# A change to a kernel

A Trainium2 kernel in raw Bass. Each change is traced through the code before it is run; then its result is given, and at the end why.

## The inputs

From the reference program:

~~~python
kernel_name = 'mk_adj_resnorm_d4_adj_r2_d1a7bd'
~~~

The reference program's inputs, by name, type and shape:

~~~text
x: float32 [8, 1024, 128]
adj: float32 [8, 1024, 1024]
L0_gnn_W: float32 [128, 256]
L0_gnn_b: float32 [128]
L1_gnn_U: float32 [128, 128]
L2_gnn_W_self_w: float32 [128, 128]
L2_gnn_W_self_b: float32 [128]
L2_gnn_W_nb_w: float32 [128, 128]
L2_gnn_W_nb_b: float32 [128]
L2_gnn_A1_w: float32 [256, 128]
L2_gnn_A1_b: float32 [128]
L2_gnn_A2_w: float32 [128, 1]
L2_gnn_A2_b: float32 [1]
L3_gnn_W: float32 [256, 128]
L3_gnn_b: float32 [128]
~~~

## The kernel

This version passes the check below. Parts that the changes do not touch are left out, as marked.

~~~python
from contextlib import ExitStack
import concourse.bass as bass
from concourse import mybir
F32 = mybir.dt.float32
U32 = mybir.dt.uint32
I32 = mybir.dt.int32
U16 = mybir.dt.uint16
ALU = mybir.AluOpType
ACT = mybir.ActivationFunctionType
AX = mybir.AxisListType
P = 128
S = 8
RING = 4
EMPTY = -3.0e38
IS_EMPTY = -2.9e38
SCORE_OFF = -1.0e30
EPS = 1e-5
class Chain:
    def __init__(self, eng, sem, base):
        self.eng, self.sem, self.base, self.n = eng, sem, base, 0
    def step(self, ins):
        self.n += 1
        ins.then_inc(self.sem, 1)
        self.eng.wait_ge(self.sem, self.base + self.n)
def gnn_stack(nc, x, adj, w0, b0, u1, ws, bs, wn, bn, a1, ab1, a2, ab2, w3, b3, out):
    B, N, D = x.shape
    T = N // P
    H = N // 512
    LOGN = N.bit_length() - 1
    t2_dram = nc.dram_tensor("t2_dram", (N, 2 * D), F32, kind="Internal").ap()
    q3_dram = nc.dram_tensor("q3_dram", (N, D), F32, kind="Internal").ap()
    rec_dram = nc.dram_tensor("rec_dram", (N, 3 * D), F32, kind="Internal").ap()
    ctx = ExitStack()
    with ctx:
        def sb(name, shape, dt=F32):
            return ctx.enter_context(nc.sbuf_tensor(name, shape, dt))
        ident = sb("ident", [P, P])
        ones = sb("ones", [P, P])
# ... lines 39 to 55 left out
        a2_row = sb("a2_row", [P, D])
# ... lines 57 to 59 left out
        ab2_col = sb("ab2_col", [P, 1])
# ... lines 61 to 69 left out
        q3 = t2[:, :, 0:D]
        hmean = sb("hmean", [P, D])
# ... lines 72 to 83 left out
        nnz = sb("nnz", [P, T])
        rounds_i = sb("rounds_i", [P, T], I32)
# ... lines 86 to 88 left out
        lonely = sb("lonely", [P, 2 * T])
        attended = sb("attended", [P, 2 * T])
        floor = sb("floor", [P, 2 * T])
        vals = sb("vals", [P, T * N])
        cols = sb("cols", [P, T * N], U16)
        top_vals = sb("top_vals", [P, S])
        top_cols = sb("top_cols", [P, S], U16)
        rec = sb("rec", [P, T * 3 * D])
        xc = sb("xc", [P, T * D])
        xe = sb("xe", [P, T * D])
        pre3 = sb("pre3", [P, T * D])
        idx = sb("idx", [P, RING, S], U32)
        ring = sb("ring", [P, RING, S * 2 * D])
        z = sb("z", [P, S, D])
        zs = sb("zs", [P, 2, S * D])
        score = sb("score", [P, 2, S])
        off = sb("off", [P, S])
        e = sb("e", [P, 2, S])
        mx = sb("mx", [P, 1])
        negm = sb("negm", [P, 2])
        rescale = sb("rescale", [P, 2])
        esum = sb("esum", [P, 2])
        total = sb("total", [P, 1])
        part = sb("part", [P, D])
        acc = sb("acc", [P, D])
        rtot = sb("rtot", [P, 1])
        psA = ctx.enter_context(nc.psum_tensor("psA", [P, N], F32))
        psB = ctx.enter_context(nc.psum_tensor("psB", [P, N], F32))
        psC = ctx.enter_context(nc.psum_tensor("psC", [P, N], F32))
        psS = ctx.enter_context(nc.psum_tensor("psS", [P, 512], F32))
        psG = ctx.enter_context(nc.psum_tensor("psG", [P, 2 * D], F32))
# ... lines 120 to 122 left out
        names = """const_mem const_pool weights w0T_ps w0T x_in adj_in x0T_ps x0T sn_ps snT rowsum act_steps
            l0_ps mvd_ready sdd_ready mvp_ready sdp_ready x1_ready diag_ready key_ps hot_ready hot_used order_ps
            orderT order2_ps perm_ready col_ps mask_ready mask_used aggT agg_ps l1_ps x2_ready x2T_ps x2T hT_ps hT
            hself_ps hself_read hnb_ps p_ps q_ps hnb_ready mean_ps t2_ready t2_stored rec_stored rec_in rows_in
            listed dve_steps dve_pair dve_row dve_list dve_attend dve_fold dve_pool dve_max dve_tile idx_ready
            ring_free shift_ready exp_done scaled folded sum_ready x3_ready x3T_ps x3T l3_ps q3_ready q3_stored
            out_ready out_stored""".split()
        s = {n: ctx.enter_context(nc.semaphore(n)) for n in names}
        filled = [ctx.enter_context(nc.semaphore(f"filled{i}")) for i in range(RING)]
        settled = {e: ctx.enter_context(nc.semaphore(f"settled_{n}")) for n, e in
# ... lines 133 to 138 left out
        rec_v = rec_dram.rearrange("(t p) d -> p t d", p=P)
        def tiled(ap, w=D):
            return ap.rearrange("p (t d) -> p t d", d=w)
        def tile(ap, t, w=D):
            return ap[:, t * w:(t + 1) * w]
        def tile_dyn(ap, t, w=D, at=0, n=None):
            return ap[:, bass.ds(t * w + at, n or w)]
        def over_d(ap, n):
            return ap.unsqueeze(2).to_broadcast([P, n, D])
        def over_n(ap, n):
            return ap.unsqueeze(1).to_broadcast([P, n, D])
        def table(eng, b, t):
            return eng.value_load(cum[0:1, bass.ds((b & 1) * (T + 1) + t, 1)] if not isinstance(b, int) or
                                  not isinstance(t, int) else cum[0:1, (b % 2) * (T + 1) + t:(b % 2) * (T + 1) + t + 1],
                                  min_val=0, max_val=B * N)
        def settle(eng):
            eng.sem_inc(settled[eng], 1)
        def slots_at(eng, t, r, first):
            return nc.s_assert_within(eng.snap(t * N + (r - first) * S), 0, T * N - S,
                                      skip_runtime_bounds_check_because="a tile has at most N / S rounds")
        block = ctx.enter_context(nc.Block())
        @block.sync
        def _(sp):
            def load(n):
                sp.dma_start(tiled(xa[:, :]), x_v[n]).then_inc(s["x_in"], 16)
                sp.dma_start(tiled(edges[:, :], N), adj_v[n]).then_inc(s["adj_in"], 16)
            def store_tables(n):
                sp.wait_ge(s["t2_ready"], n + 1)
                settle(sp)
                sp.dma_start(t2_v, t2[:, :, :]).then_inc(s["t2_stored"], 16)
                for i, src in enumerate((pre2, xb, xa)):
                    sp.dma_start(rec_v[:, :, i * D:(i + 1) * D], tiled(src[:, :])).then_inc(s["rec_stored"], 16)
            load(0)
            weights = [(w0_sb[:, :], w0), (u1_sb[:, :], u1), (ws_sb[:, :], ws), (wn_sb[:, :], wn),
                       (a1_sb[:, :, :], a1.rearrange("(h k) d -> k h d", h=2)),
                       (w3_sb[:, :, :], w3.rearrange("(h k) d -> k h d", h=2)),
                       (bs_col[:, :], bs.unsqueeze(1)), (bn_col[:, :], bn.unsqueeze(1)),
                       (ab2_col[:, :], ab2.partition_broadcast(P))]
            weights += [(row[:, :], v.partition_broadcast(P)) for row, v in
                        ((b0_row, b0), (bs_row, bs), (bn_row, bn), (ab1_row, ab1), (b3_row, b3),
                         (a2_row, a2.rearrange("k o -> (k o)")))]
            assert len(weights) == WEIGHTS
            for dst, src in weights:
                sp.dma_start(dst, src).then_inc(s["weights"], 16)
            store_tables(0)
            with sp.Fori(1, B) as n:
                sp.wait_ge(s["rec_stored"], 48 * n)
                settle(sp)
                sp.wait_ge(s["listed"], T * n)
                settle(sp)
                load(n)
                store_tables(n)
        @block.gpsimd
        def _(pool):
            nc.gpsimd.memset(ident[:, :], 0.0).then_inc(s["const_pool"], 1)
# ... lines 194 to 196 left out
            nc.gpsimd.iota(node[:, :, 0], [[P, T]], base=0, channel_multiplier=1,
                           allow_small_or_imprecise_dtypes=True).then_inc(s["const_pool"], 1)
            nc.gpsimd.iota(position[:, :], [[1, N]], base=0, channel_multiplier=0,
                           allow_small_or_imprecise_dtypes=True).then_inc(s["const_pool"], 1)
            def index(ap):
                return bass.IndirectOffsetOnAxis(ap=ap, axis=0)
            def gather(b, t0, t1, src, width, before, per_tile=None):
                with pool.Fori(t0, t1) as t:
                    if per_tile:
                        per_tile(t)
                    first, end = table(pool, b, t), table(pool, b, t + 1)
                    with pool.Fori(first, end) as r:
                        at = slots_at(pool, t, r, first)
                        g = pool.snap(r + before)
                        pool.wait_ge(s["ring_free"], g + 1)
                        settle(pool)
                        for slot in range(RING):
                            with pool.If((g & (RING - 1)) == slot):
                                nc.gpsimd.tensor_copy(idx[:, slot, :], cols[:, bass.ds(at, S)]
                                                      ).then_inc(s["idx_ready"], 1)
                                pool.wait_ge(s["idx_ready"], g + 1)
                                settle(pool)
                                for k in range(S):
                                    nc.gpsimd.indirect_dma_start(
                                        out=ring[:, slot, k * width:(k + 1) * width], out_offset=None, in_=src,
                                        in_offset=index(idx[:, slot, k:k + 1])).then_inc(filled[slot], 16)
            def sorted_rows(n):
                pool.wait_ge(s["x2_ready"], n + 1)
                pool.wait_ge(s["perm_ready"], n + 1)
                settle(pool)
                for t in range(T):
                    nc.gpsimd.indirect_dma_start(out=tile(edges, t, N), out_offset=None, in_=adj_rows,
                                                 in_offset=index(abs_next[:, t:t + 1])).then_inc(s["rows_in"], 16)
            def write_out(b):
                pool.wait_ge(s["out_ready"], b + 1)
                settle(pool)
                for t in range(T):
                    nc.gpsimd.indirect_dma_start(out=out_rows, out_offset=index(perm_abs[:, t:t + 1]),
                                                 in_=tile(xe, t), in_offset=None).then_inc(s["out_stored"], 16)
            def graph(b, dense):
                pool.wait_ge(s["t2_stored"], 16 * (b + 1))
                pool.wait_ge(s["rec_stored"], 48 * (b + 1))
                settle(pool)
                for t in range(T):
                    nc.gpsimd.indirect_dma_start(out=tile(rec, t, 3 * D), out_offset=None, in_=rec_dram,
                                                 in_offset=index(perm_next[:, t:t + 1])).then_inc(s["rec_in"], 16)
                start, finish = table(pool, b, 0), table(pool, b, T)
                def wait_listed(t):
                    pool.wait_ge(s["listed"], T * b + t + 1)
                    settle(pool)
                gather(b, 0, 1, t2_dram, 2 * D, start, wait_listed)
                with pool.If(b > 0) if not isinstance(b, int) else ExitStack():
                    write_out(b - 1)
                gather(b, 1, T, t2_dram, 2 * D, start, wait_listed)
                if dense:
                    sorted_rows(b + 1)
                pool.wait_ge(s["q3_ready"], b + 1)
                settle(pool)
                for t in range(T):
                    nc.gpsimd.indirect_dma_start(out=q3_dram, out_offset=index(perm[:, t:t + 1]), in_=q3[:, t, :],
                                                 in_offset=None).then_inc(s["q3_stored"], 16)
                pool.wait_ge(s["q3_stored"], 16 * T * (b + 1))
                settle(pool)
                gather(b, 0, T, q3_dram, D, finish)
# ... lines 261 to 267 left out
        def _(act):
            def copy(dst, src):
                return nc.scalar.activation(dst, src, ACT.Copy)
            def deviation(ready, done, n):
                act.wait_ge(s[ready], n + 1)
                nc.scalar.activation(sd[:, :], mv[:, :, 1], ACT.Sqrt, bias=eps[:, :]).then_inc(s[done], 1)
            def dense0(n):
# ... lines 275 to 281 left out
                act.sem_inc(s["rowsum"], 1)
                act.wait_ge(s["sn_ps"], n + 1)
                copy(aT[:, :], psB[:, :]).then_inc(s["snT"], 1)
            def dense1(n):
                deviation("mvd_ready", "sdd_ready", 2 * n)
            def dense2(n):
                act.wait_ge(s["order_ps"], n + 1)
                copy(nT[0:2, :], psA[0:2, :]).then_inc(s["orderT"], 1)
            def dense3(n):
                act.wait_ge(s["agg_ps"], n + 1)
                copy(aT[:, :], psB[:, :]).then_inc(s["aggT"], 1)
            def dense4(n):
                deviation("mvd_ready", "sdd_ready", 2 * n + 1)
            def tables(n):
                act.wait_ge(s["x2T_ps"], n + 1)
                copy(xT[:, :], psA[:, :]).then_inc(s["x2T"], 1)
                act.wait_ge(s["hT_ps"], n + 1)
                nc.scalar.activation(aT[:, :], psB[:, :], ACT.Identity, bias=bs_col[:, :])
                nc.scalar.activation(nT[:, :], psC[:, :], ACT.Identity, bias=bn_col[:, :]).then_inc(s["hT"], 1)
            def attend(b, t0, t1):
                start = table(act, b, 0)
                with act.Fori(table(act, b, t0), table(act, b, t1)) as r:
                    g = act.snap(r + start)
                    new = bass.ds(r & 1, 1)
                    old = bass.ds(1 - (r & 1), 1)
                    act.wait_ge(s["shift_ready"], r + 1)
                    act.wait_ge(s["folded"], r + 1)
                    nc.scalar.activation(rescale[:, new], negm[:, old], ACT.Exp, scale=-1.0, bias=negm[:, new])
                    nc.scalar.activation(e[:, new, :], score[:, new, :], ACT.Exp, bias=negm[:, new],
                                         accum_out=esum[:, new]).then_inc(s["exp_done"], 1)
                    act.wait_ge(s["exp_done"], r + 1)
                    act.wait_ge(s["sum_ready"], r + 1)
                    for k in range(S):
                        last = nc.scalar.activation(
                            zs[:, new, k * D:(k + 1) * D].rearrange("p o d -> p (o d)"),
                            ring[:, bass.ds(g & (RING - 1), 1), k * 2 * D:k * 2 * D + D].rearrange("p o d -> p (o d)"),
                            ACT.Copy, scale=e[:, new, k:k + 1].rearrange("p o k -> p (o k)"))
                    last.then_inc(s["scaled"], 1)
                    act.wait_ge(s["scaled"], r + 1)
                    act.sem_inc(s["ring_free"], 1)
            def graph(b, dense):
                act.wait_ge(s["perm_ready"], b + 1)
                settle(act)
                attend(b, 0, 1)
                for i, part_of in enumerate((dense0, dense1, dense2, dense3, dense4)):
                    if dense:
                        part_of(b + 1)
                        settle(act)
                        attend(b, i + 1, i + 2)
                attend(b, 6 if dense else 1, T)
                deviation("mvp_ready", "sdp_ready", 2 * b)
                act.wait_ge(s["x3T_ps"], b + 1)
                copy(xT[:, :], psA[:, :]).then_inc(s["x3T"], 1)
                if dense:
                    tables(b + 1)
                deviation("mvp_ready", "sdp_ready", 2 * b + 1)
            act.wait_ge(s["w0T_ps"], 1)
            copy(w0T[:, :, :].rearrange("p h d -> p (h d)"), psA[:, 0:2 * D]).then_inc(s["w0T"], 1)
            act.wait_ge(s["const_mem"], 1)
            for part_of in (dense0, dense1, dense2, dense3, dense4, tables):
                part_of(0)
# ... lines 343 to 346 left out
        def _(dve):
# ... lines 348 to 358 left out
            dve.sem_inc(s["ring_free"], RING)
            dve.sem_inc(s["folded"], 2)
            dve.sem_inc(s["sum_ready"], 2)
            def norm(c, ready, done, n, src, dst):
                for t in range(T):
                    last = v.bn_stats(stats[:, t, :], tile(src, t))
                c.step(last)
                settle(dve)
                for t in range(T):
                    last = v.bn_aggr(mv[:, t, :], stats[:, t, :])
                last.then_inc(s[ready], 1)
                dve.wait_ge(s[ready], n + 1)
                dve.wait_ge(s[done], n + 1)
                c.step(v.reciprocal(rstd[:, :], sd[:, :]))
                for t in range(T):
                    last = v.tensor_scalar(tile(dst, t), tile(src, t), mv[:, t, 0:1], rstd[:, t:t + 1],
                                           ALU.subtract, ALU.mult)
                return last
            def chain(n, at):
                return Chain(dve, s["dve_steps"], n * DENSE_STEPS[-1] + DENSE_STEPS[at])
# ... lines 379 to 400 left out
            def dense2(n):
# ... lines 402 to 418 left out
                v.tensor_scalar(lonely[:, flags], nnz[:, :], 0.0, None, ALU.is_equal)
                v.tensor_scalar(attended[:, flags], nnz[:, :], 0.0, None, ALU.is_gt)
                v.tensor_scalar(floor[:, flags], nnz[:, :], float(N), EMPTY, ALU.is_ge, ALU.mult)
                c.step(v.tensor_scalar(rounds_i[:, :], nnz[:, :], 1.0, S - 1.0, ALU.max, ALU.add))
                c.step(v.tensor_scalar(rounds_i[:, :], rounds_i[:, :], 3, None, ALU.logical_shift_right))
                c.step(v.tensor_copy(rounds_f[:, :], rounds_i[:, :]))
                c.step(v.tensor_copy(cum_f[:, 0:1], cum_f[:, T:T + 1]))
                c.step(v.tensor_tensor_scan(cum_f[:, 1:T + 1], rounds_f[:, :], zeros[:, :], cum_f[:, 0:1],
                                            ALU.add, ALU.add))
                v.tensor_copy(cum[:, bass.ds(odd * (T + 1), T + 1)], cum_f[:, :]).then_inc(s["perm_ready"], 1)
                dve.wait_ge(s["perm_ready"], n + 1)
                dve.wait_ge(s["hot_used"], T * (n + 1))
                settle(dve)
# ... lines 432 to 448 left out
            def tables(n):
                dve.wait_ge(s["hself_ps"], n + 1)
                v.tensor_tensor(tiled(xb[:, :]), tiled(psA[:, :]), over_n(bs_row[:, :], T), ALU.add
                                ).then_inc(s["hself_read"], 1)
                dve.wait_ge(s["hnb_ps"], n + 1)
                v.tensor_tensor(t2[:, :, 0:D], tiled(psB[:, :]), over_n(bn_row[:, :], T), ALU.add
                                ).then_inc(s["hnb_ready"], 1)
                dve.wait_ge(s["p_ps"], n + 1)
                v.tensor_tensor(tiled(pre2[:, :]), tiled(psC[:, :]), over_n(ab1_row[:, :], T), ALU.add)
                dve.wait_ge(s["q_ps"], n + 1)
                v.tensor_copy(t2[:, :, D:2 * D], tiled(psA[:, :])).then_inc(s["t2_ready"], 1)
                dve.wait_ge(s["mean_ps"], n + 1)
                v.tensor_copy(hmean[:, :], ps_mean)
            def list_edges(n, t):
                tc = Chain(dve, s["dve_row"], (n * T + t) * 2)
                row = mask[:, 1, :]
                tc.step(v.tensor_scalar(mask[:, 0, :], tile_dyn(edges, t, N), 0.0, EMPTY, ALU.is_equal, ALU.mult))
                tc.step(v.tensor_tensor(row, tile_dyn(edges, t, N), mask[:, 0, :], ALU.add))
                settle(dve)
                first, end = table(dve, n, t), table(dve, n, t + 1)
                with dve.Fori(first, end) as r:
                    at = slots_at(dve, t, r, first)
                    lc = Chain(dve, s["dve_list"], r * 3)
                    lc.step(v.max(top_vals[:, :], row))
                    settle(dve)
                    lc.step(v.max_index(top_cols[:, :], top_vals[:, :], row))
                    v.tensor_copy(vals[:, bass.ds(at, S)], top_vals[:, :])
                    v.tensor_copy(cols[:, bass.ds(at, S)], top_cols[:, :])
                    lc.step(v.match_replace(row, top_vals[:, :], row, EMPTY))
                    settle(dve)
                dve.sem_inc(s["listed"], 1)
            def wait_filled(g):
                for slot in range(RING):
                    with dve.If((g & (RING - 1)) == slot):
                        dve.wait_ge(filled[slot], ((g >> 2) + 1) * (S * 16))
                        settle(dve)
            def fold(r):
                par = bass.ds(r & 1, 1)
                dve.wait_ge(s["exp_done"], r + 1)
                dve.wait_ge(s["sum_ready"], r + 3)
                v.scalar_tensor_tensor(total[:, :], total[:, :], rescale[:, par], esum[:, par], ALU.mult, ALU.add)
                v.scalar_tensor_tensor(acc[:, :], acc[:, :], rescale[:, par],
                                       psG[:, bass.ds((r & 1) * D, D)], ALU.mult, ALU.add).then_inc(s["dve_fold"], 1)
                dve.wait_ge(s["dve_fold"], r + 1)
                dve.sem_inc(s["folded"], 1)
            def attend(b, t0, t1):
                start = table(dve, b, 0)
                with dve.Fori(t0, t1) as t:
                    tc = Chain(dve, s["dve_tile"], (b * T + t) * 7)
                    first, end = table(dve, b, t), table(dve, b, t + 1)
                    v.memset(acc[:, :], 0.0)
                    v.memset(negm[:, :], -EMPTY)
                    tc.step(v.memset(total[:, :], 0.0))
                    settle(dve)
                    with dve.Fori(first, end) as r:
                        rc = Chain(dve, s["dve_attend"], r * 5)
                        at = slots_at(dve, t, r, first)
                        g = dve.snap(r + start)
                        new, old = bass.ds(r & 1, 1), bass.ds(1 - (r & 1), 1)
                        rows = ring[:, bass.ds(g & (RING - 1), 1), :].rearrange("p o (k d) -> p (o k) d", d=2 * D)
                        sc = score[:, new, :].rearrange("p o k -> p (o k)")
                        wait_filled(g)
                        rc.step(v.tensor_tensor(z[:, :, :], rows[:, :, D:2 * D],
                                                over_n(tile_dyn(rec, t, 3 * D, 0, D), S), ALU.add))
                        rc.step(v.scalar_tensor_tensor(z[:, :, :], z[:, :, :], 0.0, over_n(a2_row[:, :], S),
                                                       ALU.max, ALU.mult))
                        v.tensor_scalar(off[:, :], vals[:, bass.ds(at, S)], IS_EMPTY, SCORE_OFF, ALU.is_lt, ALU.mult)
                        rc.step(v.tensor_reduce(sc, z[:, :, :], AX.X, ALU.add))
                        rc.step(v.scalar_tensor_tensor(sc, sc, ab2_col[:, :], off[:, :], ALU.add, ALU.add))
                        settle(dve)
                        rc.step(v.reduce_max(mx[:, :], sc, AX.X))
                        settle(dve)
                        with dve.If(r > first):
                            fold(r - 1)
                        v.tensor_scalar(negm[:, new], mx[:, :], -1.0, negm[:, old], ALU.mult, ALU.min
                                        ).then_inc(s["shift_ready"], 1)
                        dve.wait_ge(s["shift_ready"], r + 1)
                        settle(dve)
                    fold(end - 1)
                    one = bass.ds((b & 1 if not isinstance(b, int) else b % 2) * T + t, 1)
                    tc.step(v.reciprocal(rtot[:, :], total[:, :]))
                    tc.step(v.tensor_tensor(rtot[:, :], rtot[:, :], attended[:, one], ALU.mult))
                    tc.step(v.tensor_scalar(acc[:, :], acc[:, :], rtot[:, :], None, ALU.mult))
                    tc.step(v.scalar_tensor_tensor(acc[:, :], hmean[:, :], lonely[:, one], acc[:, :],
                                                   ALU.mult, ALU.add))
                    tc.step(v.tensor_tensor(acc[:, :], acc[:, :], tile_dyn(rec, t, 3 * D, D, D), ALU.add))
                    tc.step(v.scalar_tensor_tensor(tile_dyn(xc, t), acc[:, :], 0.0,
                                                   tile_dyn(rec, t, 3 * D, 2 * D, D), ALU.max, ALU.add))
                    settle(dve)
            def pool_pairs(b, t0, t1, dense):
                finish = table(dve, b, T)
                with dve.Fori(t0, t1) as t:
                    tc = Chain(dve, s["dve_pool"], (b * T + t) * 2)
                    first, end = table(dve, b, t), table(dve, b, t + 1)
                    one = bass.ds((b & 1 if not isinstance(b, int) else b % 2) * T + t, 1)
                    tc.step(v.tensor_scalar(acc[:, :], ones[:, :], 0.0, floor[:, one], ALU.mult, ALU.add))
                    settle(dve)
                    with dve.Fori(first, end) as r:
                        rc = Chain(dve, s["dve_max"], r * 4)
                        at = slots_at(dve, t, r, first)
                        g = dve.snap(r + finish)
                        rows = ring[:, bass.ds(g & (RING - 1), 1), 0:S * D].rearrange("p o (k d) -> p (o k) d", d=D)
                        wait_filled(g)
                        v.scalar_tensor_tensor(off[:, :], vals[:, bass.ds(at, S)], IS_EMPTY, vals[:, bass.ds(at, S)],
                                               ALU.is_gt, ALU.mult)
                        rc.step(v.tensor_tensor(z[:, :, :], rows, over_n(tile_dyn(pre3, t), S), ALU.add))
                        dve.sem_inc(s["ring_free"], 1)
                        rc.step(v.scalar_tensor_tensor(z[:, :, :], z[:, :, :], 0.0, over_d(off[:, :], S),
                                                       ALU.max, ALU.mult))
                        rc.step(v.tensor_reduce(part[:, :], z[:, :, :].rearrange("p k d -> p d k"), AX.X, ALU.max))
                        rc.step(v.tensor_tensor(acc[:, :], acc[:, :], part[:, :], ALU.max))
                        settle(dve)
                    tc.step(v.tensor_tensor(tile_dyn(xc, t), acc[:, :], tile_dyn(xe, t), ALU.add))
                    if dense:
                        list_edges(b + 1, t)
                    else:
                        settle(dve)
            def graph(b, dense):
                dve.wait_ge(s["rec_in"], 16 * T * (b + 1))
                settle(dve)
                attend(b, 0, 1)
                for i, part_of in enumerate((dense0, dense1, dense2, dense3, dense4)):
                    if dense:
                        part_of(b + 1)
                        settle(dve)
                    if i == 0:
                        attend(b, 1, 2)
                        with dve.If(b > 0) if not isinstance(b, int) else ExitStack():
                            dve.wait_ge(s["out_stored"], 16 * T * b)
                            settle(dve)
                        v.tensor_copy(perm[:, :], perm_next[:, :])
                        v.tensor_copy(perm_abs[:, :], abs_next[:, :])
                    elif dense:
                        attend(b, i + 1, i + 2)
                attend(b, 6 if dense else 2, T)
                c = Chain(dve, s["dve_pair"], b * PAIR_STEPS)
                norm(c, "mvp_ready", "sdp_ready", 2 * b, xc, xe).then_inc(s["x3_ready"], 1)
                dve.wait_ge(s["x3_ready"], b + 1)
                dve.wait_ge(s["l3_ps"], b + 1)
                v.tensor_copy(q3, tiled(psC[:, :]))
                v.tensor_tensor(tiled(pre3[:, :]), tiled(psB[:, :]), over_n(b3_row[:, :], T), ALU.add
                                ).then_inc(s["q3_ready"], 1)
                dve.wait_ge(s["q3_ready"], b + 1)
                if dense:
                    dve.wait_ge(s["rows_in"], 16 * T * (b + 2))
                settle(dve)
                pool_pairs(b, 0, 1, dense)
                if dense:
                    tables(b + 1)
                pool_pairs(b, 1, T, dense)
                norm(c, "mvp_ready", "sdp_ready", 2 * b + 1, xc, xe).then_inc(s["out_ready"], 1)
                assert c.n == PAIR_STEPS, c.n
            for part_of in (dense0, dense1, dense2, dense3, dense4, tables):
                part_of(0)
            dve.wait_ge(s["rows_in"], 16 * T)
# ... lines 604 to 610 left out
        def _(pe):
            def mm(dst, lhsT, rhs, start=True, stop=True):
                return nc.tensor.matmul(dst, lhsT, rhs, start=start, stop=stop)
            def transpose_states(src):
                for t in range(T):
                    last = nc.tensor.transpose(tile(psA, t), tile(src, t), ident[:, :])
                return last
            def rows(dst, srcT, w):
                for t in range(T):
                    last = mm(tile(dst, t), srcT[:, t * P:(t + 1) * P], w)
                return last
# ... lines 622 to 630 left out
            def dense1(n):
# ... lines 632 to 634 left out
                pe.wait_ge(s["snT"], n + 1)
                rows(psC, aT, w0T[:, 1, :]).then_inc(s["l0_ps"], 1)
                pe.wait_ge(s["diag_ready"], n + 1)
                for h in range(H):
# ... lines 639 to 669 left out
            def dense4(n):
                pe.wait_ge(s["aggT"], n + 1)
                rows(psC, aT, u1_sb[:, :]).then_inc(s["l1_ps"], 1)
            def tables(n):
                pe.wait_ge(s["x2_ready"], n + 1)
                transpose_states(xa).then_inc(s["x2T_ps"], 1)
                pe.wait_ge(s["x2T"], n + 1)
                for dst, w in ((psB, ws_sb), (psC, wn_sb)):
                    for h in range(H):
                        last = mm(dst[:, h * 512:(h + 1) * 512], w[:, :], xT[:, h * 512:(h + 1) * 512])
                last.then_inc(s["hT_ps"], 1)
                rows(psA, xT, ws_sb[:, :]).then_inc(s["hself_ps"], 1)
                pe.wait_ge(s["hT"], n + 1)
                rows(psB, xT, wn_sb[:, :]).then_inc(s["hnb_ps"], 1)
                rows(psC, aT, a1_sb[:, 0, :]).then_inc(s["p_ps"], 1)
                pe.wait_ge(s["hself_read"], n + 1)
                rows(psA, nT, a1_sb[:, 1, :]).then_inc(s["q_ps"], 1)
                pe.wait_ge(s["hnb_ready"], n + 1)
                for t in range(T):
                    last = mm(ps_mean, mean_w[:, :], t2[:, t, 0:D], t == 0, t == T - 1)
                last.then_inc(s["mean_ps"], 1)
            def attend(b, t0, t1):
                with pe.Fori(table(pe, b, t0), table(pe, b, t1)) as r:
                    pe.wait_ge(s["scaled"], r + 1)
                    for k in range(S):
                        last = mm(psG[:, bass.ds((r & 1) * D, D)], ident[:, :],
                                  zs[:, bass.ds(r & 1, 1), k * D:(k + 1) * D].rearrange("p o d -> p (o d)"),
                                  k == 0, k == S - 1)
                    last.then_inc(s["sum_ready"], 1)
            def graph(b, dense):
                pe.wait_ge(s["perm_ready"], b + 1)
                settle(pe)
                attend(b, 0, 1)
                for i, part_of in enumerate((dense0, dense1, dense2, dense3, dense4)):
                    if dense:
                        part_of(b + 1)
                        attend(b, i + 1, i + 2)
                attend(b, 6 if dense else 1, T)
                pe.wait_ge(s["x3_ready"], b + 1)
                transpose_states(xe).then_inc(s["x3T_ps"], 1)
                pe.wait_ge(s["x3T"], b + 1)
                rows(psB, xT, w3_sb[:, 0, :])
                rows(psC, xT, w3_sb[:, 1, :]).then_inc(s["l3_ps"], 1)
                if dense:
                    pe.wait_ge(s["q3_ready"], b + 1)
                    tables(b + 1)
            pe.wait_ge(s["weights"], 16 * WEIGHTS)
            pe.wait_ge(s["const_pool"], 4)
# ... lines 718 to 726 left out
            graph(B - 1, False)
WEIGHTS = 15
DENSE_STEPS = (0, 9, 16, 31, 36)
PAIR_STEPS = 4
_INS = ['x', 'adj', 'L0_gnn_W', 'L0_gnn_b', 'L1_gnn_U', 'L2_gnn_W_self_w', 'L2_gnn_W_self_b', 'L2_gnn_W_nb_w',
        'L2_gnn_W_nb_b', 'L2_gnn_A1_w', 'L2_gnn_A1_b', 'L2_gnn_A2_w', 'L2_gnn_A2_b', 'L3_gnn_W', 'L3_gnn_b']
def kernel(**inputs):
    import numpy as _np
    import concourse.bacc as _bacc
    from concourse import mybir as _mybir
    from concourse.bass_utils import run_bass_kernel_spmd as _run
    nc = _bacc.Bacc("TRN2", target_bir_lowering=False, num_devices=1)
    arrays, args = {}, []
    for name in _INS:
        a = _np.ascontiguousarray(inputs[name])
        arrays[f"in_{name}_dram"] = a
        args.append(nc.dram_tensor(f"in_{name}_dram", a.shape, _mybir.dt.from_np(a.dtype), kind="ExternalInput").ap())
    shape = inputs['x'].shape
    args.append(nc.dram_tensor("out_0_dram", shape, _mybir.dt.float32, kind="ExternalOutput").ap())
    gnn_stack(nc, *args)
    r = _run(nc, [arrays], core_ids=[0])
    return r.results[0]["out_0_dram"]
~~~

## The check

Each version is built for the chip and then run in the instruction-level simulator with its race detector on. The run must end, and the outputs must be finite and agree with the reference within bounds. A version can fail by a data race, a semaphore race, a deadlock, NaN or inf, wrong values, a read of memory that it has not written, or a refusal by the build. The simulator fills memory that was never written with NaN and refuses most reads of bytes that still belong to an earlier tile.

## Change 1, to the kernel above

~~~diff
--- before.py
+++ after.py
@@ -108,10 +108,9 @@
         negm = sb("negm", [P, 2])
         rescale = sb("rescale", [P, 2])
         esum = sb("esum", [P, 2])
-        total = sb("total", [P, 1])
+        total = sb("total", [P, T])
         part = sb("part", [P, D])
-        acc = sb("acc", [P, D])
-        rtot = sb("rtot", [P, 1])
+        rtot = sb("rtot", [P, T])
         psA = ctx.enter_context(nc.psum_tensor("psA", [P, N], F32))
         psB = ctx.enter_context(nc.psum_tensor("psB", [P, N], F32))
         psC = ctx.enter_context(nc.psum_tensor("psC", [P, N], F32))
@@ -124,9 +123,9 @@
             l0_ps mvd_ready sdd_ready mvp_ready sdp_ready x1_ready diag_ready key_ps hot_ready hot_used order_ps
             orderT order2_ps perm_ready col_ps mask_ready mask_used aggT agg_ps l1_ps x2_ready x2T_ps x2T hT_ps hT
             hself_ps hself_read hnb_ps p_ps q_ps hnb_ready mean_ps t2_ready t2_stored rec_stored rec_in rows_in
-            listed dve_steps dve_pair dve_row dve_list dve_attend dve_fold dve_pool dve_max dve_tile idx_ready
-            ring_free shift_ready exp_done scaled folded sum_ready x3_ready x3T_ps x3T l3_ps q3_ready q3_stored
-            out_ready out_stored""".split()
+            listed dve_steps dve_pair dve_row dve_list dve_attend dve_max idx_ready
+            ring_free shift_ready exp_done scaled folded sum_ready x3_ready x3T_ps x3T l3_ps q3_ready pre3_ready q3_stored
+            out_ready out_stored landed""".split()
         s = {n: ctx.enter_context(nc.semaphore(n)) for n in names}
         filled = [ctx.enter_context(nc.semaphore(f"filled{i}")) for i in range(RING)]
         settled = {e: ctx.enter_context(nc.semaphore(f"settled_{n}")) for n, e in
@@ -181,13 +180,31 @@
             for dst, src in weights:
                 sp.dma_start(dst, src).then_inc(s["weights"], 16)
             store_tables(0)
-            with sp.Fori(1, B) as n:
-                sp.wait_ge(s["rec_stored"], 48 * n)
+            def relay(b, t0, t1, before):
+                with sp.Fori(table(sp, b, t0), table(sp, b, t1)) as r:
+                    g = sp.snap(r + before)
+                    for slot in range(RING):
+                        with sp.If((g & (RING - 1)) == slot):
+                            sp.wait_ge(filled[slot], ((g >> 2) + 1) * (S * 16))
+                            sp.sem_inc(s["landed"], 1)
+            def graph(b, dense):
+                sp.wait_ge(s["perm_ready"], b + 1)
                 settle(sp)
-                sp.wait_ge(s["listed"], T * n)
-                settle(sp)
-                load(n)
-                store_tables(n)
+                if dense:
+                    sp.wait_ge(s["rec_stored"], 48 * (b + 1))
+                    settle(sp)
+                    sp.wait_ge(s["listed"], T * (b + 1))
+                    settle(sp)
+                    load(b + 1)
+                start, finish = table(sp, b, 0), table(sp, b, T)
+                relay(b, 0, T, start)
+                relay(b, 0, 1, finish)
+                if dense:
+                    store_tables(b + 1)
+                relay(b, 1, T, finish)
+            with sp.Fori(0, B - 1) as b:
+                graph(b, True)
+            graph(B - 1, False)
         @block.gpsimd
         def _(pool):
             nc.gpsimd.memset(ident[:, :], 0.0).then_inc(s["const_pool"], 1)
@@ -316,8 +333,9 @@
                             zs[:, new, k * D:(k + 1) * D].rearrange("p o d -> p (o d)"),
                             ring[:, bass.ds(g & (RING - 1), 1), k * 2 * D:k * 2 * D + D].rearrange("p o d -> p (o d)"),
                             ACT.Copy, scale=e[:, new, k:k + 1].rearrange("p o k -> p (o k)"))
-                    last.then_inc(s["scaled"], 1)
-                    act.wait_ge(s["scaled"], r + 1)
+                        if k % (S // 2) == S // 2 - 1:
+                            last.then_inc(s["scaled"], 1)
+                    act.wait_ge(s["scaled"], 2 * r + 2)
                     act.sem_inc(s["ring_free"], 1)
             def graph(b, dense):
                 act.wait_ge(s["perm_ready"], b + 1)
@@ -419,7 +437,7 @@
                 v.tensor_scalar(lonely[:, flags], nnz[:, :], 0.0, None, ALU.is_equal)
                 v.tensor_scalar(attended[:, flags], nnz[:, :], 0.0, None, ALU.is_gt)
                 v.tensor_scalar(floor[:, flags], nnz[:, :], float(N), EMPTY, ALU.is_ge, ALU.mult)
-                c.step(v.tensor_scalar(rounds_i[:, :], nnz[:, :], 1.0, S - 1.0, ALU.max, ALU.add))
+                c.step(v.tensor_scalar(rounds_i[:, :], nnz[:, :], S + 1.0, S - 1.0, ALU.max, ALU.add))
                 c.step(v.tensor_scalar(rounds_i[:, :], rounds_i[:, :], 3, None, ALU.logical_shift_right))
                 c.step(v.tensor_copy(rounds_f[:, :], rounds_i[:, :]))
                 c.step(v.tensor_copy(cum_f[:, 0:1], cum_f[:, T:T + 1]))
@@ -466,106 +484,94 @@
                 tc.step(v.tensor_tensor(row, tile_dyn(edges, t, N), mask[:, 0, :], ALU.add))
                 settle(dve)
                 first, end = table(dve, n, t), table(dve, n, t + 1)
-                with dve.Fori(first, end) as r:
+                def take(r, lc):
                     at = slots_at(dve, t, r, first)
-                    lc = Chain(dve, s["dve_list"], r * 3)
+                    settle(dve)
                     lc.step(v.max(top_vals[:, :], row))
                     settle(dve)
                     lc.step(v.max_index(top_cols[:, :], top_vals[:, :], row))
-                    v.tensor_copy(vals[:, bass.ds(at, S)], top_vals[:, :])
-                    v.tensor_copy(cols[:, bass.ds(at, S)], top_cols[:, :])
+                    v.scalar_tensor_tensor(vals[:, bass.ds(at, S)], top_vals[:, :], IS_EMPTY, top_vals[:, :],
+                                           ALU.is_gt, ALU.mult)
+                    return v.tensor_copy(cols[:, bass.ds(at, S)], top_cols[:, :])
+                take(first, Chain(dve, s["dve_list"], first * 3)).then_inc(s["dve_list"], 1)
+                with dve.Fori(first + 1, end) as r:
+                    lc = Chain(dve, s["dve_list"], r * 3)
                     lc.step(v.match_replace(row, top_vals[:, :], row, EMPTY))
-                    settle(dve)
+                    take(r, lc)
                 dve.sem_inc(s["listed"], 1)
-            def wait_filled(g):
-                for slot in range(RING):
-                    with dve.If((g & (RING - 1)) == slot):
-                        dve.wait_ge(filled[slot], ((g >> 2) + 1) * (S * 16))
-                        settle(dve)
-            def fold(r):
+            def fold(t, r):
                 par = bass.ds(r & 1, 1)
                 dve.wait_ge(s["exp_done"], r + 1)
+                v.scalar_tensor_tensor(total[:, bass.ds(t, 1)], total[:, bass.ds(t, 1)], rescale[:, par],
+                                       esum[:, par], ALU.mult, ALU.add)
                 dve.wait_ge(s["sum_ready"], r + 3)
-                v.scalar_tensor_tensor(total[:, :], total[:, :], rescale[:, par], esum[:, par], ALU.mult, ALU.add)
-                v.scalar_tensor_tensor(acc[:, :], acc[:, :], rescale[:, par],
-                                       psG[:, bass.ds((r & 1) * D, D)], ALU.mult, ALU.add).then_inc(s["dve_fold"], 1)
-                dve.wait_ge(s["dve_fold"], r + 1)
-                dve.sem_inc(s["folded"], 1)
+                v.scalar_tensor_tensor(tile_dyn(xc, t), tile_dyn(xc, t), rescale[:, par],
+                                       psG[:, bass.ds((r & 1) * D, D)], ALU.mult, ALU.add
+                                       ).then_inc(s["folded"], 1)
+            def scores(b, t, r, first, start, last_tile):
+                rc = Chain(dve, s["dve_attend"], r * 5)
+                at = slots_at(dve, t, r, first)
+                g = dve.snap(r + start)
+                new, old = bass.ds(r & 1, 1), bass.ds(1 - (r & 1), 1)
+                rows = ring[:, bass.ds(g & (RING - 1), 1), :].rearrange("p o (k d) -> p (o k) d", d=2 * D)
+                sc = score[:, new, :].rearrange("p o k -> p (o k)")
+                v.tensor_scalar(off[:, :], vals[:, bass.ds(at, S)], 0.0, SCORE_OFF, ALU.is_equal, ALU.mult)
+                dve.wait_ge(s["landed"], g + 1)
+                rc.step(v.tensor_tensor(z[:, :, :], rows[:, :, D:2 * D],
+                                        over_n(tile_dyn(rec, t, 3 * D, 0, D), S), ALU.add))
+                rc.step(v.scalar_tensor_tensor(z[:, :, :], z[:, :, :], 0.0, over_n(a2_row[:, :], S),
+                                               ALU.max, ALU.mult))
+                settle(dve)
+                rc.step(v.tensor_reduce(sc, z[:, :, :], AX.X, ALU.add))
+                rc.step(v.scalar_tensor_tensor(sc, sc, ab2_col[:, :], off[:, :], ALU.add, ALU.add))
+                settle(dve)
+                v.reduce_max(mx[:, :], sc, AX.X)
+                if last_tile is not None:
+                    fold(last_tile, r - 1)
+                if r is first:
+                    rc.step(v.memset(negm[:, :], -EMPTY))
+                else:
+                    dve.wait_ge(s["folded"], r + 2)
+                v.tensor_scalar(negm[:, new], mx[:, :], -1.0, negm[:, old], ALU.mult, ALU.min
+                                ).then_inc(s["shift_ready"], 1)
             def attend(b, t0, t1):
                 start = table(dve, b, 0)
-                with dve.Fori(t0, t1) as t:
-                    tc = Chain(dve, s["dve_tile"], (b * T + t) * 7)
+                def one_tile(t, last_tile):
                     first, end = table(dve, b, t), table(dve, b, t + 1)
-                    v.memset(acc[:, :], 0.0)
-                    v.memset(negm[:, :], -EMPTY)
-                    tc.step(v.memset(total[:, :], 0.0))
-                    settle(dve)
-                    with dve.Fori(first, end) as r:
-                        rc = Chain(dve, s["dve_attend"], r * 5)
-                        at = slots_at(dve, t, r, first)
-                        g = dve.snap(r + start)
-                        new, old = bass.ds(r & 1, 1), bass.ds(1 - (r & 1), 1)
-                        rows = ring[:, bass.ds(g & (RING - 1), 1), :].rearrange("p o (k d) -> p (o k) d", d=2 * D)
-                        sc = score[:, new, :].rearrange("p o k -> p (o k)")
-                        wait_filled(g)
-                        rc.step(v.tensor_tensor(z[:, :, :], rows[:, :, D:2 * D],
-                                                over_n(tile_dyn(rec, t, 3 * D, 0, D), S), ALU.add))
-                        rc.step(v.scalar_tensor_tensor(z[:, :, :], z[:, :, :], 0.0, over_n(a2_row[:, :], S),
-                                                       ALU.max, ALU.mult))
-                        v.tensor_scalar(off[:, :], vals[:, bass.ds(at, S)], IS_EMPTY, SCORE_OFF, ALU.is_lt, ALU.mult)
-                        rc.step(v.tensor_reduce(sc, z[:, :, :], AX.X, ALU.add))
-                        rc.step(v.scalar_tensor_tensor(sc, sc, ab2_col[:, :], off[:, :], ALU.add, ALU.add))
-                        settle(dve)
-                        rc.step(v.reduce_max(mx[:, :], sc, AX.X))
-                        settle(dve)
-                        with dve.If(r > first):
-                            fold(r - 1)
-                        v.tensor_scalar(negm[:, new], mx[:, :], -1.0, negm[:, old], ALU.mult, ALU.min
-                                        ).then_inc(s["shift_ready"], 1)
-                        dve.wait_ge(s["shift_ready"], r + 1)
-                        settle(dve)
-                    fold(end - 1)
-                    one = bass.ds((b & 1 if not isinstance(b, int) else b % 2) * T + t, 1)
-                    tc.step(v.reciprocal(rtot[:, :], total[:, :]))
-                    tc.step(v.tensor_tensor(rtot[:, :], rtot[:, :], attended[:, one], ALU.mult))
-                    tc.step(v.tensor_scalar(acc[:, :], acc[:, :], rtot[:, :], None, ALU.mult))
-                    tc.step(v.scalar_tensor_tensor(acc[:, :], hmean[:, :], lonely[:, one], acc[:, :],
-                                                   ALU.mult, ALU.add))
-                    tc.step(v.tensor_tensor(acc[:, :], acc[:, :], tile_dyn(rec, t, 3 * D, D, D), ALU.add))
-                    tc.step(v.scalar_tensor_tensor(tile_dyn(xc, t), acc[:, :], 0.0,
-                                                   tile_dyn(rec, t, 3 * D, 2 * D, D), ALU.max, ALU.add))
-                    settle(dve)
+                    scores(b, t, first, first, start, last_tile)
+                    with dve.Fori(first + 1, end) as r:
+                        scores(b, t, r, first, start, t)
+                if t0 == 0:
+                    one_tile(0, None)
+                else:
+                    with dve.Fori(t0, t1) as t:
+                        one_tile(t, t - 1)
             def pool_pairs(b, t0, t1, dense):
                 finish = table(dve, b, T)
                 with dve.Fori(t0, t1) as t:
-                    tc = Chain(dve, s["dve_pool"], (b * T + t) * 2)
                     first, end = table(dve, b, t), table(dve, b, t + 1)
-                    one = bass.ds((b & 1 if not isinstance(b, int) else b % 2) * T + t, 1)
-                    tc.step(v.tensor_scalar(acc[:, :], ones[:, :], 0.0, floor[:, one], ALU.mult, ALU.add))
-                    settle(dve)
                     with dve.Fori(first, end) as r:
-                        rc = Chain(dve, s["dve_max"], r * 4)
+                        rc = Chain(dve, s["dve_max"], r * 3)
                         at = slots_at(dve, t, r, first)
                         g = dve.snap(r + finish)
                         rows = ring[:, bass.ds(g & (RING - 1), 1), 0:S * D].rearrange("p o (k d) -> p (o k) d", d=D)
-                        wait_filled(g)
-                        v.scalar_tensor_tensor(off[:, :], vals[:, bass.ds(at, S)], IS_EMPTY, vals[:, bass.ds(at, S)],
-                                               ALU.is_gt, ALU.mult)
+                        dve.wait_ge(s["landed"], g + 1)
                         rc.step(v.tensor_tensor(z[:, :, :], rows, over_n(tile_dyn(pre3, t), S), ALU.add))
                         dve.sem_inc(s["ring_free"], 1)
-                        rc.step(v.scalar_tensor_tensor(z[:, :, :], z[:, :, :], 0.0, over_d(off[:, :], S),
-                                                       ALU.max, ALU.mult))
+                        rc.step(v.scalar_tensor_tensor(z[:, :, :], z[:, :, :], 0.0,
+                                                       over_d(vals[:, bass.ds(at, S)], S), ALU.max, ALU.mult))
                         rc.step(v.tensor_reduce(part[:, :], z[:, :, :].rearrange("p k d -> p d k"), AX.X, ALU.max))
-                        rc.step(v.tensor_tensor(acc[:, :], acc[:, :], part[:, :], ALU.max))
-                        settle(dve)
-                    tc.step(v.tensor_tensor(tile_dyn(xc, t), acc[:, :], tile_dyn(xe, t), ALU.add))
+                        v.tensor_tensor(tile_dyn(xc, t), tile_dyn(xc, t), part[:, :], ALU.max)
                     if dense:
                         list_edges(b + 1, t)
-                    else:
-                        settle(dve)
             def graph(b, dense):
+                c = Chain(dve, s["dve_pair"], b * PAIR_STEPS)
+                flags = bass.ds((b & 1 if not isinstance(b, int) else b % 2) * T, T)
+                v.memset(total[:, :], 0.0)
+                c.step(v.memset(xc[:, :], 0.0))
                 dve.wait_ge(s["rec_in"], 16 * T * (b + 1))
                 settle(dve)
+                rec_v3 = tiled(rec[:, :], 3 * D)
                 attend(b, 0, 1)
                 for i, part_of in enumerate((dense0, dense1, dense2, dense3, dense4)):
                     if dense:
@@ -578,24 +584,38 @@
                             settle(dve)
                         v.tensor_copy(perm[:, :], perm_next[:, :])
                         v.tensor_copy(perm_abs[:, :], abs_next[:, :])
+                        c.step(v.tensor_tensor(tiled(xe[:, :]), over_n(hmean[:, :], T), over_d(lonely[:, flags], T),
+                                               ALU.mult))
+                        c.step(v.tensor_tensor(tiled(xe[:, :]), tiled(xe[:, :]), rec_v3[:, :, D:2 * D], ALU.add))
+                        settle(dve)
                     elif dense:
                         attend(b, i + 1, i + 2)
                 attend(b, 6 if dense else 2, T)
-                c = Chain(dve, s["dve_pair"], b * PAIR_STEPS)
+                end = table(dve, b, T)
+                fold(T - 1, end - 1)
+                c.step(v.reciprocal(rtot[:, :], total[:, :]))
+                c.step(v.tensor_tensor(rtot[:, :], rtot[:, :], attended[:, flags], ALU.mult))
+                c.step(v.tensor_tensor(tiled(xc[:, :]), tiled(xc[:, :]), over_d(rtot[:, :], T), ALU.mult))
+                c.step(v.tensor_tensor(xc[:, :], xc[:, :], xe[:, :], ALU.add))
+                c.step(v.scalar_tensor_tensor(tiled(xc[:, :]), tiled(xc[:, :]), 0.0, rec_v3[:, :, 2 * D:3 * D],
+                                              ALU.max, ALU.add))
                 norm(c, "mvp_ready", "sdp_ready", 2 * b, xc, xe).then_inc(s["x3_ready"], 1)
                 dve.wait_ge(s["x3_ready"], b + 1)
+                c.step(v.tensor_copy(tiled(xc[:, :]), over_d(floor[:, flags], T)))
                 dve.wait_ge(s["l3_ps"], b + 1)
-                v.tensor_copy(q3, tiled(psC[:, :]))
+                v.tensor_copy(q3, tiled(psC[:, :])).then_inc(s["q3_ready"], 1)
                 v.tensor_tensor(tiled(pre3[:, :]), tiled(psB[:, :]), over_n(b3_row[:, :], T), ALU.add
-                                ).then_inc(s["q3_ready"], 1)
-                dve.wait_ge(s["q3_ready"], b + 1)
+                                ).then_inc(s["pre3_ready"], 1)
+                dve.wait_ge(s["pre3_ready"], b + 1)
                 if dense:
                     dve.wait_ge(s["rows_in"], 16 * T * (b + 2))
                 settle(dve)
                 pool_pairs(b, 0, 1, dense)
                 if dense:
                     tables(b + 1)
+                    settle(dve)
                 pool_pairs(b, 1, T, dense)
+                c.step(v.tensor_tensor(xc[:, :], xc[:, :], xe[:, :], ALU.add))
                 norm(c, "mvp_ready", "sdp_ready", 2 * b + 1, xc, xe).then_inc(s["out_ready"], 1)
                 assert c.n == PAIR_STEPS, c.n
             for part_of in (dense0, dense1, dense2, dense3, dense4, tables):
@@ -690,8 +710,9 @@
                 last.then_inc(s["mean_ps"], 1)
             def attend(b, t0, t1):
                 with pe.Fori(table(pe, b, t0), table(pe, b, t1)) as r:
-                    pe.wait_ge(s["scaled"], r + 1)
                     for k in range(S):
+                        if k % (S // 2) == 0:
+                            pe.wait_ge(s["scaled"], 2 * r + 1 + k // (S // 2))
                         last = mm(psG[:, bass.ds((r & 1) * D, D)], ident[:, :],
                                   zs[:, bass.ds(r & 1, 1), k * D:(k + 1) * D].rearrange("p o d -> p (o d)"),
                                   k == 0, k == S - 1)
@@ -711,7 +732,7 @@
                 rows(psB, xT, w3_sb[:, 0, :])
                 rows(psC, xT, w3_sb[:, 1, :]).then_inc(s["l3_ps"], 1)
                 if dense:
-                    pe.wait_ge(s["q3_ready"], b + 1)
+                    pe.wait_ge(s["pre3_ready"], b + 1)
                     tables(b + 1)
             pe.wait_ge(s["weights"], 16 * WEIGHTS)
             pe.wait_ge(s["const_pool"], 4)
@@ -727,7 +748,7 @@
             graph(B - 1, False)
 WEIGHTS = 15
 DENSE_STEPS = (0, 9, 16, 31, 36)
-PAIR_STEPS = 4
+PAIR_STEPS = 14
 _INS = ['x', 'adj', 'L0_gnn_W', 'L0_gnn_b', 'L1_gnn_U', 'L2_gnn_W_self_w', 'L2_gnn_W_self_b', 'L2_gnn_W_nb_w',
         'L2_gnn_W_nb_b', 'L2_gnn_A1_w', 'L2_gnn_A1_b', 'L2_gnn_A2_w', 'L2_gnn_A2_b', 'L3_gnn_W', 'L3_gnn_b']
 def kernel(**inputs):
~~~

### Trace

1. Hunks in order.
 - Tiles: `total` and `rtot` widen to `[P, T]`; `acc` is gone, with `xc` taking its place.
 - Semaphores: `dve_row` stays; `dve_fold`, `dve_pool`, `dve_tile` go; `pre3_ready` and `landed` are new.
 - SP: `relay` waits on `filled[slot]` and increments `landed`; loads and stores move into `graph`.
 - ScalarE: `scaled` rises twice a round; its own wait is `2 * r + 2`.
 - `rounds_i`: lower clamp goes from 1.0 to `S + 1.0`.
 - `list_edges`: first round peeled, `take` shared, `vals` zeroed where empty; chain `dve_list`.
 - `fold`, `scores`, `attend`: rewritten; chain `dve_attend`, semaphores `folded`, `shift_ready`.
 - `pool_pairs`: chain `dve_max` at `r * 3`.
 - Vector `graph`: tail math over all tiles; `PAIR_STEPS` 14.
 - TensorE: two waits on `scaled` per round; `pre3_ready` guards `tables`.

2. Space: `acc` (512 bytes per partition if D is 128) is removed, while `total` and `rtot` gain a few columns. Growth is nil, so no sum is needed.

3. SP relay. At b = 0, SP waits `perm_ready` ≥ 1, then `rec_stored` ≥ 48 and `listed` ≥ T, then loads graph 1. Could SP block the relay that the Vector engine needs? `listed` for graph 0 is raised by the prologue, whose final lines are left out, and by `list_edges(b + 1, t)` afterwards, which for graph b + 1 happens in `pool_pairs` of graph b. So `listed` ≥ T(b + 1) at SP's graph b does not depend on SP's own relay for graph b. For g = 0, SP waits `filled[0]` ≥ 128: eight gathers times 16. For g = 4 it waits 256 on the same slot. A second batch in the slot needs `ring_free`, which follows the consumer, which follows `landed` ≥ g + 1. Each wait therefore sees only full batches. No cycle here.

4. Halved `scaled`. Round 0: ScalarE increments after k = 3 and k = 7, giving 2, and waits for 2. TensorE waits 1 before k = 0 and 2 before k = 4. Round 1: 3 and 4. Does ScalarE overwrite `zs[:, new]` too soon? `act.wait_ge(s["sum_ready"], r + 1)` with the initial 2 means that round r − 2's matmuls finished. The counts match.

5. `rounds_i`: with nnz = 0, max(0, 9) + 7 = 16, shifted by 3 gives 2. Every tile has at least two rounds. With nnz = N the figure is (N + 7) >> 3 = N / 8, still inside `T * N`. So each tile has a first round and at least one trip of `Fori(first + 1, end)`.

6. `list_edges` chain, base `r * 3`. Peeled round 0: `v.max` gives 1, `v.max_index` gives 2, and the returned copy takes `.then_inc(s["dve_list"], 1)`, giving 3. Round 1, base 3: `match_replace` waits 4, `max` 5, `max_index` 6, and the closing copy has no increment. Round 2, base 6: waits 7. A following tile's peeled round likewise begins at 3 × first and adds 3. The multiplier is three on both paths, so this chain balances.

7. `dve_max`: three steps (`tensor_tensor`, `scalar_tensor_tensor`, `tensor_reduce`) against `r * 3`. It balances.

8. `dve_pair`: `memset` of `xc` 1; two `xe` steps 3; `reciprocal`, `rtot`, product, sum and final `scalar_tensor_tensor` 8; `norm` adds 2, giving 10; floor copy 11; pooled sum 12; second `norm` 14. `assert c.n == PAIR_STEPS` holds at trace time.

9. `dve_attend`: does every round of `scores` add five to match `Chain(dve, s["dve_attend"], r * 5)`? The removed code had five: `tensor_tensor`, `scalar_tensor_tensor`, `tensor_reduce`, `scalar_tensor_tensor`, and `rc.step(v.reduce_max(...))`. Now `v.reduce_max(mx[:, :], sc, AX.X)` stands without a step. The fifth step exists only in
 `if r is first: rc.step(v.memset(negm[:, :], -EMPTY))`.
 The other branch is `dve.wait_ge(s["folded"], r + 2)`, which increments nothing. `fold` increments `folded`, not `dve_attend`. The last `tensor_scalar` increments `shift_ready`.

10. By hand, taking the first tile's `first` as 0. Call `scores(b, t, first, first, ...)`: `r is first` is true, since the same object is passed twice. Waits 1, 2, 3, 4, then 5 after the memset; the semaphore is 5.
 Loop trip r = 1: the loop variable is another object, so the else branch is traced. Base 5: waits 6, 7, 8, 9. The semaphore ends at 9.
 Round r = 2, either another trip of tile 0 or the peeled round of tile 1: base 10. The first `rc.step(v.tensor_tensor(z...))` raises it to 10 and then runs `wait_ge(dve_attend, 11)`. The Vector engine is the only printed incrementer, and it is the engine that waits. Nothing raises 10 to 11.

11. Is round 2 sure to occur? Each tile has at least 2 rounds by step 5, and T is above one, as the unchanged `attend(b, i + 1, i + 2)` calls with i up to 4 need several tiles. So round 2 exists whatever the adjacency. Could an unseen line raise `dve_attend`? The printed use is confined to `scores`, and a one-time offset in the prologue would have shifted the old passing count as well, weakening its waits; the shortfall also grows by one on each non-first round, so a constant could not cover it.

12. Would something stop the run before round 2? Round 0: `total` and `xc` are cleared ahead of `c.step`. `negm` is set by the memset and waited for before `tensor_scalar`; `mx` precedes the memset in the queue. Round 1: `fold(0, 0)` waits `exp_done` ≥ 1, so ScalarE has read `negm` and written `rescale` and `esum`. `sum_ready` ≥ 3 is the initial 2 plus round 0's matmuls, so `psG` is complete before it is read. `folded` ≥ 3 is the initial 2 plus that fold. ScalarE's round 1 wait `folded` ≥ 2 is met from the start. `off` is rewritten after the step that read it. No unordered access between engines appears in these rounds.

13. Remaining places, later in time. After the last `pool_pairs` without `dense`, `v.tensor_tensor(tile_dyn(xc, t), ..., ALU.max)` has no increment and is followed by `c.step(v.tensor_tensor(xc..., xe...))`, reading `xc`. The Trainium skill's Vector engine page says the pipeline drain does not make a same-engine read-after-write safe, so this is a possible race. `reciprocal(rtot, total)` after the final fold also lacks its own wait on `total`, though one `xc` instruction intervenes, which that page lists as enough. Both lie beyond the first graph's attention rounds.

14. Weighing: the `dve_attend` shortfall is met in round 2 of the first graph on every schedule and leaves the Vector engine waiting for its own increment. ScalarE then waits on `shift_ready`, TensorE on `scaled`, GpSimd on `ring_free` once the ring fills. The possible `xc` race is never reached. The forecast is a hang.

Verdict before the run: it deadlocks (chance of passing: 4 in 100).

### Result

The version failed with a data race.

~~~text
RaceCondition: Single-core race (core 0)
READ(cols) without proper synchronization with prior op WRITE(cols) which is DVE instruction #138, but this READ is only synchronized with DVE instructions through #136.
Prior Instruction I-4787 : DVE TensorCopy out=[dt.uint16@cols_set:R[DVE_tmp_4790][[8192, 128], [1, 8]]] in=[dt.uint16@top_cols_set:[[8, 128], [1, 8]]] 
Current Instruction I-905 :  PL TensorCopy out=[dt.uint32@idx_set+24:[[32, 128], [1, 8]]] in=[dt.uint16@cols_set:R[Pool_tmp_912][[8192, 128], [1, 8]]]  update:S[idx_ready]++1
~~~

## Trying a fix

GpSimd's copy of `cols` into `idx` (I-905) is ordered only through Vector instruction #136, while the `cols` copy is #138. In `take` these match `max_index`, waited for by `lc.step`, and the copy two instructions later. In the loop that copy has no increment, and `dve.sem_inc(s["listed"], 1)` runs on the sequencer. Moving `match_replace` to the round's front removed the wait that covered the last copies. `listed` must rise on completion: an engine instruction after the loop supplies that and leaves `dve_list` at three per round. The same slip leaves the last `xc` maximum and final `total` unwaited before Vector reads. Steps 9 and 10's `dve_attend` shortfall remains behind the race: a non-first round's `reduce_max` must supply the fifth increment.

~~~diff
--- before.py
+++ after.py
@@ -499,5 +499,5 @@
                     lc.step(v.match_replace(row, top_vals[:, :], row, EMPTY))
                     take(r, lc)
-                dve.sem_inc(s["listed"], 1)
+                v.memset(mx[:, :], 0.0).then_inc(s["listed"], 1)
             def fold(t, r):
                 par = bass.ds(r & 1, 1)
@@ -526,5 +526,7 @@
                 rc.step(v.scalar_tensor_tensor(sc, sc, ab2_col[:, :], off[:, :], ALU.add, ALU.add))
                 settle(dve)
-                v.reduce_max(mx[:, :], sc, AX.X)
+                reduced = v.reduce_max(mx[:, :], sc, AX.X)
+                if r is not first:
+                    reduced.then_inc(s["dve_attend"], 1)
                 if last_tile is not None:
                     fold(last_tile, r - 1)
@@ -552,5 +554,5 @@
                     first, end = table(dve, b, t), table(dve, b, t + 1)
                     with dve.Fori(first, end) as r:
-                        rc = Chain(dve, s["dve_max"], r * 3)
+                        rc = Chain(dve, s["dve_max"], r * 4)
                         at = slots_at(dve, t, r, first)
                         g = dve.snap(r + finish)
@@ -562,7 +564,11 @@
                                                        over_d(vals[:, bass.ds(at, S)], S), ALU.max, ALU.mult))
                         rc.step(v.tensor_reduce(part[:, :], z[:, :, :].rearrange("p k d -> p d k"), AX.X, ALU.max))
-                        v.tensor_tensor(tile_dyn(xc, t), tile_dyn(xc, t), part[:, :], ALU.max)
+                        v.tensor_tensor(tile_dyn(xc, t), tile_dyn(xc, t), part[:, :], ALU.max
+                                        ).then_inc(s["dve_max"], 1)
                     if dense:
                         list_edges(b + 1, t)
+                    else:
+                        dve.wait_ge(s["dve_max"], end * 4)
+                        settle(dve)
             def graph(b, dense):
                 c = Chain(dve, s["dve_pair"], b * PAIR_STEPS)
@@ -594,4 +600,5 @@
                 end = table(dve, b, T)
                 fold(T - 1, end - 1)
+                dve.wait_ge(s["folded"], end + 2)
                 c.step(v.reciprocal(rtot[:, :], total[:, :]))
                 c.step(v.tensor_tensor(rtot[:, :], rtot[:, :], attended[:, flags], ALU.mult))
~~~

The `memset` of the free `mx` follows the last `cols` copy in the Vector queue, so its increment of `listed` covers it. Each attention round now adds five to `dve_attend`, and each pooling round four to `dve_max`, making `end * 4` exact. Initial 2 plus `end` folds gives `folded` `end + 2`. No tile or semaphore is added. Remaining risks are left-out lines using `xe`, SP's new loops, and numerical differences hidden behind the race; a pass is likelier than not. Chance of passing: 77 in 100.

The patched version failed with a data race.

~~~text
RaceCondition: Single-core race (core 0)
WRITE(xc) without proper synchronization with prior op READ(xc) which is DVE instruction #836, but this WRITE is only synchronized with DVE instructions through #835.
Prior Instruction I-7366 : DVE TensorScalarPtr wait:S[dve_pair]>=R[DVE_tmp_7363] out=[dt.float32@xe_set:[[1024, 128], [1, 128]]] in=[dt.float32@xc_set:[[1024, 128], [1, 128]], dt.float32@mv_set:[[16, 128], [1, 1]], dt.float32@rstd_set:[[8, 128], [1, 1]]] op0=AluOpType.subtract reverse0=False op1=AluOpType.mult reverse1=False apply_transpose=False is_tensor_scalar_addr=False is_scalar_tensor_tensor=False is_tensor_tensor_scan=False negate_second_output=False 
Current Instruction I-4803 : DVE Memset out=[dt.float32@xc_set:[[1024, 128], [1, 1024]]] mode=Const constant=0  update:S[dve_pair]++1
  F
~~~

### A second try, on top of the first

The first fault is gone: the run got past `cols` and through a whole graph, and another fault that it hid now shows. The message, cut after a lone F, names I-4803, the new `memset` of `xc` opening Vector `graph`. Prior read #836 is the closing `norm`'s first `tensor_scalar`, which reads `xc` into `xe` and waited on `dve_pair`; #835 is the `reciprocal` which that wait covers. The group's last `tensor_scalar` increments `out_ready`, but the Vector engine never waits for it, so the next graph may clear `xc` under the reads. Change 1 moved this write to the graph's start; formerly `xc` was first written after the tile's waits. The repair must wait for `out_ready` at `b + 1` and settle before the loop's back edge, ordering all T reads.

~~~diff
--- before.py
+++ after.py
@@ -625,4 +625,6 @@
                 c.step(v.tensor_tensor(xc[:, :], xc[:, :], xe[:, :], ALU.add))
                 norm(c, "mvp_ready", "sdp_ready", 2 * b + 1, xc, xe).then_inc(s["out_ready"], 1)
+                dve.wait_ge(s["out_ready"], b + 1)
+                settle(dve)
                 assert c.n == PAIR_STEPS, c.n
             for part_of in (dense0, dense1, dense2, dense3, dense4, tables):
~~~

The last `tensor_scalar` of each closing `norm` raises `out_ready` to `b + 1`, so the wait covers every earlier `xc` read before the next `memset`. It depends on no other engine and adds no cycle; `PAIR_STEPS` stays 14. The other reuses of `total`, `mx`, `off`, `part` and `z` have later waits between. Left to prove are the last graph without `dense`, the `b > 0` path, left-out uses of `xe`, and the output values. Chance of passing: 82 in 100.

The patched version passed the check.

The pass confirms completion cover for `cols` and order before the second graph's `xc` memset; it was not run on a chip. The patch cures the first fault and supplies the wait that the check asked for in the second; no run shows that the second pair goes wrong on a chip. It makes the next graph's first memsets wait for the closing `norm`, and adds one memset of `mx` per listed tile only to carry `listed`. No run tested the `folded`, `dve_max` or `dve_attend` hunks alone, so none is proven by itself.

## Why change 1 failed

The rule that decides the case: a semaphore that publishes data must not rise before the last write of that data has completed. The increment may ride on that write or on a later compute instruction of the same engine, or follow a wait that covers the write. The Trainium skill's PSUM page says semaphore operations run on the sequencer, which waits only for earlier instructions to be dispatched, so an increment there is not a completion signal. Before the change, the wait on each round's closing `match_replace` stood between the copies and `listed`. With that cover gone from a tile's last round, a chip could gather with stale indices.

The second run's rule: the check also wants a wait that covers a Vector read, or an explicit drain, before a later Vector write of the same bytes; queue order is not enough for it.

The trace in hindsight. Step 6 counted correctly but stopped short. It saw that "the closing copy has no increment", then concluded only that "this chain balances". A balanced count does not by itself order the data. Reading on to `dve.sem_inc(s["listed"], 1)` and Pool's read of `cols` would have shown the race. Step 3 treated `listed` only as a count, and step 12's claim of no unordered access skipped the listing. Step 8 counted the `memset` of `xc` without asking what had read `xc` in the graph before.

The shortfall in steps 9 to 11 is sound arithmetic: four increments in a non-first round against a base of `r * 5`. That hang was not run. Step 14 ranked it first wrongly: `ring_free` starts at `RING`, so Pool can gather rounds 0 to 3 before round 2 of attention. The message's `idx_set+24` is slot 3 (eight elements a slot), which round 3 fills.

The patched version removes the shortfall with `reduced.then_inc(s["dve_attend"], 1)`. It also orders step 13's `xc` pair by a wait on `dve_max` and its `total` pair by one on `folded`.

To carry over. When a loop is rotated so that an awaited instruction moves from its end to its start, check what the last trip leaves unawaited before a bare `sem_inc` that publishes its data. When a write moves to the start of an outer loop, check it against the last reads of the trip before.
